# A change to a kernel

A Trainium2 kernel in raw Bass. Each change is traced through the code before it is run; then its result is given, and at the end why.

## The inputs

The reference program's inputs, by name, type and shape:

~~~text
x: float32 [1, 256, 512]
ctx_512: float32 [1, 4096, 128]
L0_xattn_Wq: float32 [2048, 512]
L0_xattn_w_kc_q: float32 [16, 128, 384]
L0_xattn_w_kc_kv: float32 [16, 128, 128]
L0_xattn_W_qr: float32 [16, 384, 64]
L0_xattn_W_kr: float32 [16, 128, 64]
L0_xattn_Wo: float32 [512, 2048]
L0_attn_Wqa: float32 [512, 128]
L0_attn_Wqb: float32 [128, 1536]
L0_attn_Wkva: float32 [512, 192]
L0_attn_Wkvb: float32 [128, 1024]
L0_attn_Wo: float32 [512, 512]
L0_ffn_router_w: float32 [32, 512]
L0_ffn_e_bias: float32 [32]
L0_ffn_W_gate: float32 [32, 512, 256]
L0_ffn_W_up: float32 [32, 512, 256]
L0_ffn_W_down: float32 [32, 256, 512]
L0_ffn_shared_gate: float32 [512, 512]
L0_ffn_shared_up: float32 [512, 512]
L0_ffn_shared_down: float32 [512, 512]
~~~

## The kernel

This version passes the check below. Parts that the changes do not touch are left out, as marked.

~~~python
from contextlib import ExitStack
import numpy as np
import concourse.bass as bass
from concourse import mybir
F32 = mybir.dt.float32
BF16 = mybir.dt.bfloat16
ACT = mybir.ActivationFunctionType
ALU = mybir.AluOpType
AX = mybir.AxisListType
P = 128
T = 256
TT = T // P
D = 512
DC = D // P
L = 4096
LT = L // P
H = 16
NPAIR = H // 2
K = 128
CQ = 384
R = 64
GROUP = 4
SLOTS = 2 * LT // GROUP
HALF = SLOTS // 2
VW = 2 * K + 1
CW = K + 1
NH2 = 16
PE2, NOPE = 64, 32
QW = PE2 + NOPE
V2 = 32
E = 32
FI = 256
FC = FI // P
CAP = 10
SLOT = 32
GE = P // SLOT
NG = E // GE
W_GU = DC * 2 * FI
W_EXP = W_GU + FC * D
RING = 13
RING_LOW, RING_MID = 8, 11
TRIOS = (NG + 2) // 3
QK_BUFS, SM_BUFS = 4, 5
SH_EARLY = 3
XPW = E * CAP + SLOT - CAP
ROUTE_GROUPS, TOP_GROUPS, TOP_EXPERTS, ROUTE_SCALE = 8, 3, 4, 2.5
NEG = -3.0e38
FILL = 3.0e38
EPS = 1e-5
C_ID, C_MASK, C_EARLY, C_ONES, C_IOTA, C_COS, C_SIN = 0, 128, 512, 640, 768, 784, 1040
C_END = 1296
W_PAIR = DC * 2 * K + (CQ // P) * 2 * K + (CQ // P) * 2 * R
CHUNKS = L // 512
MAXIMA = CHUNKS * TT
def plan(first, after):
    keys = [(1, c, c if first else 2 * c - 4) for c in range(0 if first else 2, CHUNKS)]
    keys += [(2, c, SLOTS - 4 + c) for c in range(2)] if after else []
    at = [2, 3, 4, 4, 5, 6, 6, 7, 8, 8, 9, 10, 10, 11, 12, 13] if first else [None, None, *range(BIAS_SLOT)]
    maxima = [(1, m, slot) for m, slot in enumerate(at) if slot is not None]
    maxima += [(2, m, BIAS_SLOT + m) for m in range(2)] if after else []
    return [[[(d, n) for d, n, slot in what if slot == s] for what in (keys, maxima)] for s in range(SLOTS)]
BIAS_SLOT = SLOTS - 2
ENTRY, STEADY, LAST_BUT_ONE, LAST = plan(True, True), plan(False, True), plan(False, False), [[[], []]] * SLOTS
# ... lines 64 to 85 left out
ROPE_AFTER = 3 * (DC + 2) - 1
PER_ROPE = 7
PER_STEP = 2
BEFORE = before_loop()
PAIR_BUFS = 6
def expert(k):
    trio, r = k // GE // 3, k // GE % 3
    each = min(3, NG - 3 * trio)
    return 12 * trio + each * (k % GE) + r
def wait(eng, sem, value):
    if isinstance(value, int) and value <= 0:
        return
    eng.wait_ge(sem, value)
def wait_apart(eng, sem, value, passed):
    if not isinstance(value, int):
        eng.wait_ge(sem, value)
        eng.sem_inc(passed, 1)
    else:
        wait(eng, sem, value)
def layer(nc, a, out):
    with ExitStack() as ctx:
        def sb(name, shape, dt=F32):
            return ctx.enter_context(nc.sbuf_tensor(name, shape, dt))
        def ps(name, cols):
            return ctx.enter_context(nc.psum_tensor(name, [P, cols], F32))
        def sem(name):
            return ctx.enter_context(nc.semaphore(name))
        top = [0]
        arena = sb("arena", [P, 53200])
        def cut(cols, at=None):
            o = top[0] if at is None else at
            if at is None:
                top[0] += cols
            return arena[:, o:o + cols]
# ... lines 120 to 128 left out
        k2 = cut(L).bitcast(BF16).rearrange("p (j l) -> p j l", j=2)
        p_f = cut(2048).rearrange("p (b n) -> p b n", b=2)
        p_hi = cut(1024).bitcast(BF16).rearrange("p (b n) -> p b n", b=2)
        p_lo = cut(1024).bitcast(BF16).rearrange("p (b n) -> p b n", b=2)
        q_at = top[0]
        q1_all = cut(H * T // 2).bitcast(BF16).rearrange("p (h s) -> p h s", h=H)
# ... lines 135 to 225 left out
        b_mm, b_copied, qhk_mm, qhk_copied, q_mm, qhi_done, qlo_done = (
            sem(n) for n in ("b_mm", "b_copied", "qhk_mm", "qhk_copied", "q_mm", "qhi_done", "qlo_done"))
        s_scores, s_phi, s_pf, s_hi, s_pv, s_out = (
            sem(n) for n in ("s_scores", "s_phi", "s_pf", "s_hi", "s_pv", "s_out"))
        s_plo = [sem(n) for n in ("s_plo_even", "s_plo_odd")]
        s_kmm, s_khi, s_kfree, s_mmm, s_mfree = (sem(n) for n in ("s_kmm", "s_khi", "s_kfree", "s_mmm", "s_mfree"))
        s_mx, s_negm, s_tmm, s_bias, s_rsum = (sem(n) for n in ("s_mx", "s_negm", "s_tmm", "s_bias", "s_rsum"))
        k_copied = [[sem(f"k_copied{j}{half}") for half in range(2)] for j in range(2)]
        q_copied = [sem(f"q_copied{j}") for j in range(2)]
        qmax_copied, next_copied = sem("qmax_copied"), sem("next_copied")
        ctx_done = sem("ctx_done")
        ct_mm, ct_copied, lat_mm, lat_copied, o1_mm, x1_done = (
# ... lines 238 to 253 left out
        sh_mm, sh_silu, sh_done, gu_mm, gu_silu, hid_done, hT_mm, hT_copied, y_mm, y_copied, comb_mm, x3_done = (
            sem(n) for n in ("sh_mm", "sh_silu", "sh_done", "gu_mm", "gu_silu", "hid_done", "hT_mm", "hT_copied",
                             "y_mm", "y_copied", "comb_mm", "x3_done"))
        sp_passed, pool_passed = sem("sp_passed"), sem("pool_passed")
        block = ctx.enter_context(nc.Block())
        @block.sync
        def _(sp):
            sp.dma_start(x, a["x"].rearrange("a (s p) d -> p (a s) d", p=P)).then_inc(ld_x, 16)
            sp.dma_start(const, a["const"]).then_inc(ld_const, 16)
            def load_pair(n):
                if n >= PAIR_BUFS:
                    sp.wait_ge(b_mm, 2 * (n - PAIR_BUFS + 1))
                sp.dma_start(w_pair[:, n % PAIR_BUFS, :], a["w_pair"][n]).then_inc(ld_pair[n % PAIR_BUFS], 16)
            def load_context(n):
                t = slice(8 * n, 8 * n + 8)
                sp.dma_start(ctx_in[:, t, :], a["ctx"][:, t, :]).then_inc(ld_ctx[n], 16)
                sp.dma_start(rope[:, t], a["rope"][:, t]).then_inc(ld_ctx[n], 16)
# ... lines 271 to 280 left out
            def copy_keys(q):
                def keys_of(j, half):
                    src, c = slice(R * j, R * j + R), slice(L // 2 * half, L // 2 * (half + 1))
                    wait_apart(sp, s_kfree, q * CHUNKS + CHUNKS // 2 * (half + 1), sp_passed)
                    wait_apart(sp, s_scores, (q - 1) * SLOTS + HALF * j + HALF // 2 * (half + 1), sp_passed)
                    sp.dma_start(k1[0:R, j, c], k_hi[src, c]).then_inc(k_copied[j][half], 16)
                    sp.dma_start(k1[R:2 * R, j, c], k_lo[src, c]).then_inc(k_copied[j][half], 16)
                    sp.dma_start(k2[0:R, j, c], k_hi[src, c]).then_inc(k_copied[j][half], 16)
                def queries_of(j):
                    wait_apart(sp, s_scores, (q - 1) * SLOTS + HALF * (j + 1), sp_passed)
                    sp.dma_start(q1[:, j, :], q1_all[:, bass.ds(q * 2 + j, 1), :].rearrange("p a s -> p (a s)")).then_inc(q_copied[j], 16)
                    sp.dma_start(q2[0:R, j, :], q2_all[0:R, bass.ds(q * 2 + j, 1), :].rearrange("p a s -> p (a s)")).then_inc(q_copied[j], 16)
                keys_of(0, 0)
                queries_of(0)
                keys_of(1, 0)
                keys_of(0, 1)
                keys_of(1, 1)
                queries_of(1)
            sp.wait_ge(qhi_done, 2)
            sp.wait_ge(qlo_done, 2)
            copy_keys(0)
            sp.wait_ge(qhi_done, H)
            sp.wait_ge(qlo_done, H)
            sp.dma_start(w_a, a["w_a"]).then_inc(ld_wa, 16)
            sp.dma_start(w_router, a["w_router"]).then_inc(ld_router, 16)
            sp.dma_start(bias_e, a["e_bias"].partition_broadcast(P)).then_inc(ld_bias, 16)
            sp.dma_start(wkv, a["w_kv"]).then_inc(ld_wkv, 16)
            sp.dma_start(wo1, a["w_o1"]).then_inc(ld_wo1, 16)
            with sp.Fori(1, NPAIR) as q:
                copy_keys(q)
            sp.wait_ge(s_pv, NPAIR * SLOTS)
            sp.dma_start(w_qb, a["w_qb"]).then_inc(ld_qb, 16)
            sp.dma_start(w_kvb, a["w_kvb"]).then_inc(ld_kvb, 16)
            sp.wait_ge(ctx_done, H)
            sp.dma_start(wo2, a["w_o2"]).then_inc(ld_wo2, 16)
            def load_expert(k, part, done):
                sp.dma_start(ring[k % RING][:, part], a["w_exp"][expert(k)][:, part]).then_inc(done[k % RING], 16)
            gate_up, down = slice(0, W_GU), slice(W_GU, W_EXP)
            def load_whole(k):
                load_expert(k, gate_up, ld_gu)
                load_expert(k, down, ld_down)
            for k in range(RING_LOW):
                load_whole(k)
            sp.wait_ge(o1_mm, H + 1)
            for k in range(RING_LOW, RING_MID):
                load_whole(k)
            sp.wait_ge(q2_mm, NH2)
            sp.dma_start(sh_in, a["w_shared_in"].rearrange("p (i n c k) -> p i n c k", i=DC, n=2, c=DC)).then_inc(ld_shared[0], 16)
            sp.wait_ge(pT_mm, NH2)
            load_whole(RING_MID)
            sp.wait_ge(x2_mm, TT)
            sp.dma_start(sd, a["w_shared_out"].rearrange("p (c n) -> p c n", c=DC)).then_inc(ld_shared[1], 16)
            sp.wait_ge(sh_mm, SH_EARLY)
            load_whole(RING_MID + 1)
            for g in range((E - RING + GE - 1) // GE):
                new = range(RING + GE * g, min(RING + GE * (g + 1), E))
                sp.wait_ge(gu_mm, g + 1)
                for k in new:
                    load_expert(k, gate_up, ld_gu)
                sp.wait_ge(y_mm, g + 1)
                for k in new:
                    load_expert(k, down, ld_down)
            for s in range(TT):
                sp.wait_ge(x3_done, s + 1)
                sp.dma_start(out.rearrange("a (s p) d -> p (a s) d", p=P)[:, s, :], x[:, s, :]).then_inc(stored, 16)
            sp.wait_ge(stored, TT * 16)
        @block.gpsimd
        def _(pool):
            for n in range(4):
                pool.wait_ge(ld_ctx[n], 32)
                wait(pool, kr_done, n - 1)
                t = slice(8 * n, 8 * n + 8)
                for half in range(2):
                    sin = rope[:, t, 1, 32 * half:32 * half + 32].unsqueeze(3).to_broadcast([P, 8, 32, 2])
                    o = slice(64 * half, 64 * half + 64)
                    i = slice(64 - 64 * half, 128 - 64 * half)
                    nc.gpsimd.tensor_tensor(kr2[:, n % 2, :, o].rearrange("p t (i e) -> p t i e", e=2),
                                            ctx_in[:, t, i].rearrange("p t (i e) -> p t i e", e=2),
                                            sin, ALU.mult).then_inc(rot_done, 1)
            def bring(q):
                wait_apart(pool, s_mmm, q * MAXIMA, pool_passed)
                nc.gpsimd.tensor_copy(q_max, q1_all[:, bass.ds(q * 2, 2), :]).then_inc(qmax_copied, 1)
                nc.gpsimd.tensor_copy(wkr_now[:, 0, :], wkr_hi[:, bass.ds(q * P, P)]).then_inc(qmax_copied, 1)
                nc.gpsimd.tensor_copy(wkr_now[:, 1, :], wkr_lo[:, bass.ds(q * P, P)]).then_inc(qmax_copied, 1)
            def bring_next(q):
                if not (isinstance(q, int) and q == 2):
                    wait_apart(pool, s_mmm, (q - 1) * MAXIMA + 2, pool_passed)
                nc.gpsimd.tensor_copy(q_max_next, q1_all[:, bass.ds(q * 2, 2), :]).then_inc(next_copied, 1)
                nc.gpsimd.tensor_copy(wkr_next[:, 0, :], wkr_hi[:, bass.ds(q * P, P)]).then_inc(next_copied, 1)
                nc.gpsimd.tensor_copy(wkr_next[:, 1, :], wkr_lo[:, bass.ds(q * P, P)]).then_inc(next_copied, 1)
            def low_part(p, s):
                wait_apart(pool, s_pf, p * SLOTS + s + 1, pool_passed)
                wait_apart(pool, s_pv, p * SLOTS + s - 1, pool_passed)
                nc.gpsimd.tensor_tensor(p_lo[:, s % 2, :], p_f[:, s % 2, :], p_hi[:, s % 2, :], ALU.subtract).then_inc(s_plo[0], 1)
            pool.wait_ge(qhi_done, 2)
            pool.wait_ge(wkr_split, 2)
            bring(0)
            pool.wait_ge(kr_done, 4)
            pool.wait_ge(qmax_copied, 3)
            one2 = float(np.array([0x3F803F80], np.uint32).view(np.float32)[0])
            nc.gpsimd.memset(arena[R:R + 1, k2_at:k2_at + L], one2).then_inc(ones_done, 1)
            pool.wait_ge(ones_done, 1)
            def normalise(h):
                o = ctx_all[:, :, bass.ds(h, 1), :].rearrange("p s a d -> p (s a) d")
                wait_apart(pool, s_rsum, h + 1, pool_passed)
                nc.gpsimd.tensor_tensor(o, raw[:, :, 0:K], rsum.unsqueeze(2).to_broadcast([P, TT, K]), ALU.mult).then_inc(ctx_done, 1)
            pool.wait_ge(qhi_done, H)
            bring(1)
            def body(p, after=True):
                for s in range(0, SLOTS, 2):
                    if s == 0 and not (isinstance(p, int) and p == 0):
                        normalise(p * 2 - 1)
                    if s == HALF:
                        normalise(p * 2)
                    low_part(p, s)
                    if after and s == 4:
                        bring_next(p + 2)
                    if after and s == BIAS_SLOT - 2:
                        bring(p + 2)
            body(0)
            with pool.Fori(1, NPAIR - 2) as p:
                body(p)
            body(NPAIR - 2, after=False)
            body(NPAIR - 1, after=False)
            normalise(H - 1)
            for h in range(NH2):
                pool.wait_ge(q2_turned, 2 * h + 2)
                q = qk[0:PE2, h % QK_BUFS, 0:T]
                nc.gpsimd.tensor_tensor(q, q, rope_b[0:PE2, h % 2, :], ALU.add).then_inc(q2_done, 1)
            pool.wait_ge(pT_mm, NH2)
            pool.wait_ge(q2_done, NH2)
            nc.gpsimd.memset(ow, 0.0).then_inc(cleared, 1)
            pool.wait_ge(x2_mm, TT)
            nc.gpsimd.memset(xpT[:, :, E * CAP:XPW], 0.0).then_inc(cleared, 1)
            pool.wait_ge(xp_mm, DC)
            pool.wait_ge(ow_done, 2 * TT)
            nc.gpsimd.memset(hT, 0.0).then_inc(cleared, 1)
        @block.scalar
        def _(act):
            def std(n):
                m = mv.rearrange("p (s c) -> p s c", c=4)
                for s in range(TT):
                    act.wait_ge(ln_var, TT * (n - 1) + s + 1)
                    nc.scalar.activation(m[:, s, 2:3], m[:, s, 1:2], ACT.Sqrt).then_inc(ln_std, 1)
                for s in range(TT):
                    act.wait_ge(ln_tr, TT * (n - 1) + s + 1)
                    nc.scalar.copy(xnT[:, :, P * s:P * s + P], psE[s].rearrange("p (c s) -> p c s", c=DC)).then_inc(ln_T, 1)
            std(1)
            def rope_high(n):
                act.wait_ge(kr_done, n + 1)
                nc.scalar.copy(vx[:, 8 * n:8 * n + 8, 0:K], kr[:, n % 2]).then_inc(vhi_done, 1)
                act.wait_ge(krT_done, n + 1)
                nc.scalar.copy(kt_hi[:, 1024 * n:1024 * n + 1024], psS[0][:, :]).then_inc(kthi_done, 1)
                if n == 2:
                    act.wait_ge(ld_wkr, 16)
                    nc.scalar.copy(wkr_hi, wkr_in).then_inc(wkr_split, 1)
            def query(what, h):
                if what == "hk":
                    act.wait_ge(qhk_mm, h + 1)
                    wait(act, q_mm, h - 1)
                    nc.scalar.copy(qhk[:, h % 2, :], psO[h % 2][:, 0:T]).then_inc(qhk_copied, 1)
                elif what == "b":
                    act.wait_ge(b_mm, h + 1)
                    nc.scalar.copy(b_dup[:, h % 2, :].rearrange("p (a r) -> p a r", a=2),
                                   psF[h % 2][:, 0:R].unsqueeze(1).to_broadcast([P, 2, R])).then_inc(b_copied, 1)
                else:
                    act.wait_ge(q_mm, h + 1)
                    nc.scalar.copy(q1_all[:, h, :], psF[h % 2][:, T:2 * T]).then_inc(qhi_done, 1)
            def keys_high(q, c):
                act.wait_ge(s_kmm, q * CHUNKS + c + 1)
                if c % (CHUNKS // 2) == 0:
                    wait(act, k_copied[0][c // (CHUNKS // 2)], q * 48)
                    wait(act, k_copied[1][c // (CHUNKS // 2)], q * 48)
                bank = psE[c % 2] if isinstance(q, int) and q == 0 else psO[1]
                nc.scalar.copy(k_hi[:, 512 * c:512 * c + 512], bank[:, :]).then_inc(s_khi, 1)
            def body(p, todo):
                for s in range(SLOTS):
                    t = p * SLOTS + s
                    act.wait_ge(s_scores, t + 1)
                    wait(act, s_hi, t - 1)
                    wait(act, s_plo[s % 2], p * HALF + s // 2)
                    nc.scalar.activation(p_hi[:, s % 2, :], psS[s % 2][:, :], ACT.Exp).then_inc(s_phi, 1)
                    nc.scalar.activation(p_f[:, s % 2, :], psS[s % 2][:, :], ACT.Exp).then_inc(s_pf, 1)
                    for d, c in todo[s][0]:
                        keys_high(p + d, c)
            for what, n, *rest in BEFORE:
                if what == "rope":
                    rope_high(n)
                elif what == "k":
                    keys_high(0, n)
                elif what not in "mt" and (what != "hk" or rest[0] == DC - 1):
                    query(what, n)
            body(0, ENTRY)
            with act.Fori(1, NPAIR - 2) as p:
                body(p, STEADY)
            body(NPAIR - 2, LAST_BUT_ONE)
            body(NPAIR - 1, LAST)
            for h in range(H):
                act.wait_ge(ct_mm, h + 1)
                wait(act, lat_mm, h - 1)
                nc.scalar.copy(ctxT[:, h % 2, :], psS[0][:, 512 * (h % 2):512 * (h % 2) + T]).then_inc(ct_copied, 1)
            std(2)
            act.wait_ge(qa_mm, 1)
            nc.scalar.copy(qa, psA[0][:, 0:T]).then_inc(qa_copied, 1)
            act.wait_ge(qa_mm, 2)
            nc.scalar.copy(ckv, psA[1][:, 0:T]).then_inc(qa_copied, 1)
            def nope_part(h):
                act.wait_ge(nope_mm, h // 4 + 1)
                wait(act, s2_mm, h - QK_BUFS + 1)
                nc.scalar.copy(qk[PE2:QW, h % QK_BUFS, :], psA[1][NOPE * (h % 4):NOPE * (h % 4 + 1), :]).then_inc(qk_copied, 1)
                if h == 0:
                    for st in range(TT):
                        act.wait_ge(v_mm, st + 1)
                        nc.scalar.copy(v2[:, st, :], psF[st][:, :]).then_inc(v_copied, 1)
            def exps(h):
                m = sm[:, h % SM_BUFS, :]
                act.wait_ge(s2_max, h + 1)
                nc.scalar.activation(m[:, 0:P], m[:, 0:P], ACT.Exp, bias=negm2[:, h, 0:1],
                                     accum_out=sums2[:, 0, h:h + 1]).then_inc(s2_exp, 1)
                nc.scalar.activation(m[:, P:3 * P], m[:, P:3 * P], ACT.Exp, bias=negm2[:, h, 1:2],
                                     accum_out=sums2[:, 1, h:h + 1]).then_inc(s2_exp, 1)
            def weights_back(h):
                act.wait_ge(pT_mm, h + 1)
                wait(act, o2_mm, h - 1)
                nc.scalar.copy(pT[:, h % 2, :], psA[0][:, 0:3 * P]).then_inc(pT_copied, 1)
# ... lines 506 to 517 left out
            def group_silu(g):
                act.wait_ge(gu_mm, g + 1)
                wait(act, hT_mm, g - 1)
                nc.scalar.activation(hid[:, g % 2, :], psF[g % 2][:, 0:FI], ACT.Silu).then_inc(gu_silu, 1)
            def group_back(g):
                act.wait_ge(hT_mm, g + 1)
                if g == 0:
                    act.wait_ge(cleared, 3)
                wait(act, y_mm, g - 2)
                o = CAP * (g % 3)
                nc.scalar.copy(hT[:, g % 3].rearrange("p c (j n) -> p (c j) n", j=GE)[:, :, o:o + CAP],
                               psE[g % 2][:, 0:FI].rearrange("p (j n) -> p j n", n=SLOT)[:, :, 0:CAP]).then_inc(hT_copied, 1)
            def shared_silu(i):
                act.wait_ge(sh_mm, i + 1)
                nc.scalar.activation(hs[:, i, :], sh_bank[i][:, 0:T], ACT.Silu).then_inc(sh_silu, 1)
# ... lines 533 to 548 left out
        @block.vector
        def _(dve):
            def low_query(h):
                dve.wait_ge(qhi_done, h + 1)
                nc.vector.tensor_tensor(q2_all[0:R, h, :], psF[h % 2][0:R, T:2 * T], q1_all[0:R, h, :], ALU.subtract).then_inc(qlo_done, 1)
            steps = [0]
            def link(ins):
                steps[0] += 1
                ins.then_inc(dve_step, 1)
                dve.wait_ge(dve_step, steps[0])
            def moments(n, s):
                st = bn[:, 6 * s:6 * s + 6]
                m = mv[:, 4 * s:4 * s + 4]
                link(nc.vector.bn_stats(st, x[:, s, :]))
                link(nc.vector.bn_aggr(m[:, 0:2], st))
                nc.vector.tensor_scalar_add(m[:, 1:2], m[:, 1:2], EPS).then_inc(ln_var, 1)
            def normalised(n, s):
                m = mv[:, 4 * s:4 * s + 4]
                dve.wait_ge(ln_std, TT * (n - 1) + s + 1)
                link(nc.vector.reciprocal(m[:, 3:4], m[:, 2:3]))
                nc.vector.tensor_scalar(xn[:, s, :], x[:, s, :], m[:, 0:1], m[:, 3:4],
                                        ALU.subtract, ALU.mult).then_inc(ln_xn, 1)
            def residual(s, bank, done):
                nc.vector.tensor_tensor(x[:, s, :], bank[:, :], x[:, s, :], ALU.add).then_inc(done, 1)
                dve.wait_ge(done, s + 1)
            dve.wait_ge(ld_x, 16)
            for s in range(TT):
                moments(1, s)
            for s in range(TT):
                normalised(1, s)
            dve.wait_ge(ld_const, 16)
            nc.vector.tensor_copy(ident_b, ident).then_inc(ident_done, 1)
            link(nc.vector.memset(vx[:, :, K:K + 1], 1.0))
            def rope_rows(n):
                t = slice(8 * n, 8 * n + 8)
                dve.wait_ge(ld_ctx[n], 32)
                wait(dve, vhi_done, n - 1)
                wait(dve, krT_done, n - 1)
                link(nc.vector.tensor_tensor(kr[:, n % 2].rearrange("p t (i e) -> p t i e", e=2),
                                             ctx_in[:, t, :].rearrange("p t (i e) -> p t i e", e=2),
                                             rope[:, t, 0, :].unsqueeze(3).to_broadcast([P, 8, 64, 2]), ALU.mult))
                dve.wait_ge(rot_done, 2 * n + 2)
                nc.vector.tensor_tensor(kr[:, n % 2], kr[:, n % 2], kr2[:, n % 2], ALU.add).then_inc(kr_done, 1)
            def rope_low(n):
                t = slice(8 * n, 8 * n + 8)
                dve.wait_ge(vhi_done, n + 1)
                nc.vector.tensor_tensor(vx[:, t, K + 1:VW], kr[:, n % 2], vx[:, t, 0:K], ALU.subtract).then_inc(vlo_done, 1)
                dve.wait_ge(vlo_done, n + 1)
                dve.wait_ge(kthi_done, n + 1)
                nc.vector.tensor_tensor(kt_lo[:, 1024 * n:1024 * n + 1024], psS[0][:, :],
                                        kt_hi[:, 1024 * n:1024 * n + 1024], ALU.subtract).then_inc(ktlo_done, 1)
                if n == 2:
                    dve.wait_ge(wkr_split, 1)
                    nc.vector.tensor_tensor(wkr_lo, wkr_in, wkr_hi, ALU.subtract).then_inc(wkr_split, 1)
            def keys_low(q, c):
                dve.wait_ge(s_khi, q * CHUNKS + c + 1)
                bank = psE[c % 2] if isinstance(q, int) and q == 0 else psO[1]
                nc.vector.tensor_tensor(k_lo[:, 512 * c:512 * c + 512], bank[:, :], k_hi[:, 512 * c:512 * c + 512], ALU.subtract).then_inc(s_kfree, 1)
            def maximum(q, m):
                c, st = m // TT, m % TT
                dve.wait_ge(s_mmm, q * MAXIMA + m + 1)
                nc.vector.reduce_max(maxes[:, :, st, c], psM[:, :].rearrange("p (j n) -> p j n", j=2), AX.X).then_inc(s_mfree, 1)
                if m == MAXIMA - 1:
                    dve.wait_ge(s_mfree, q * MAXIMA + MAXIMA)
                    nc.vector.reduce_max(mx4, maxes.rearrange("p j s c -> p (j s) c"), AX.X).then_inc(s_mx, 1)
                    dve.wait_ge(s_mx, q + 1)
                    nc.vector.tensor_scalar_mul(negm, mx4, -1.0).then_inc(s_negm, 1)
            def bias_rows(q):
                wait(dve, s_scores, q * SLOTS)
                dve.wait_ge(s_tmm, q + 1)
                nc.vector.tensor_copy(q2[R:R + 1, :, :], psO[1][R:R + 1, :].rearrange("p (j s) -> p j s", j=2)).then_inc(s_bias, 1)
            def head_out(p, j):
                hd = p * 2 + j
                dve.wait_ge(s_pv, hd * HALF + HALF)
                wait(dve, ctx_done, hd)
                nc.vector.tensor_copy(raw, psC).then_inc(s_out, 1)
                dve.wait_ge(s_out, hd + 1)
                nc.vector.reciprocal(rsum, raw[:, :, K]).then_inc(s_rsum, 1)
            def body(p, todo):
                for s in range(SLOTS):
                    t = p * SLOTS + s
                    if s == 0 and not (isinstance(p, int) and p == 0):
                        head_out(p - 1, 1)
                    if s == HALF:
                        head_out(p, 0)
                    keys, maxima = todo[s]
                    if s == BIAS_SLOT and todo is not LAST:
                        bias_rows(p + 1)
                    for d, m in maxima[0:1]:
                        maximum(p + d, m)
                    if s % 2:
                        dve.wait_ge(s_pf, t + 1)
                        wait(dve, s_pv, t - 1)
                        nc.vector.tensor_tensor(p_lo[:, s % 2, :], p_f[:, s % 2, :], p_hi[:, s % 2, :], ALU.subtract).then_inc(s_plo[1], 1)
                    for d, c in keys:
                        keys_low(p + d, c)
                    for d, m in maxima[1:2]:
                        maximum(p + d, m)
            for what, n, *rest in BEFORE:
                if what == "e":
                    low_query(n)
                    if n == 0:
                        rope_rows(0)
                elif what == "rope":
                    if n < 3:
                        rope_rows(n + 1)
                    rope_low(n)
                elif what == "k":
                    keys_low(0, n)
                elif what == "m":
                    maximum(0, n)
                elif what == "t":
                    bias_rows(0)
            body(0, ENTRY)
            with dve.Fori(1, NPAIR - 2) as p:
                body(p, STEADY)
            body(NPAIR - 2, LAST_BUT_ONE)
            body(NPAIR - 1, LAST)
            head_out(NPAIR - 1, 1)
            for h in range(H):
                dve.wait_ge(lat_mm, h + 1)
                wait(dve, o1_mm, h - 1)
                nc.vector.tensor_copy(latT[:, h % 2, :], psA[h % 2][:, 0:T]).then_inc(lat_copied, 1)
            for s in range(TT):
                dve.wait_ge(o1_mm, H + s)
                residual(s, psO[s], x1_done)
                moments(2, s)
            for s in range(TT):
                normalised(2, s)
            cos2, sin2 = const[:, C_COS:C_COS + T], const[:, C_SIN:C_SIN + T]
            def turn(out_ap, bank, b, done):
                nc.vector.tensor_tensor(out_ap, bank[0:PE2, 0:T], cos2[0:PE2, :], ALU.mult).then_inc(done, 1)
                nc.vector.tensor_tensor(rope_b[0:PE2, b, :], bank[PE2:P, 0:T], sin2[PE2:P, :], ALU.mult).then_inc(done, 1)
            dve.wait_ge(kpe_mm, 1)
            kpe = qk[0:PE2, 0, T:2 * T]
            turn(kpe, psO[0], 0, kpe_turned)
            dve.wait_ge(kpe_turned, 2)
            nc.vector.tensor_tensor(kpe, kpe, rope_b[0:PE2, 0, :], ALU.add).then_inc(kpe_done, 1)
            dve.wait_ge(kpe_done, 1)
            scale = float(np.float32(1.0) / np.sqrt(np.float32(QW)))
            for h in range(NH2 + 1):
                if h < NH2:
                    dve.wait_ge(q2_mm, h + 1)
                    wait(dve, s2_mm, h - QK_BUFS + 1)
                    wait(dve, q2_done, h - 1)
                    turn(qk[0:PE2, h % QK_BUFS, 0:T], psE[h % 2], h % 2, q2_turned)
                if h:
                    g = h - 1
                    m = sm[:, g % SM_BUFS, :]
                    dve.wait_ge(s2_mm, h)
                    wait(dve, pT_mm, g - SM_BUFS + 1)
                    link(nc.vector.scalar_tensor_tensor(m, psF[g % 2][:, 0:3 * P], scale, const[:, C_MASK:C_MASK + 3 * P], ALU.mult, ALU.add))
                    nc.vector.tensor_reduce(negm2[:, g, 0:1], m[:, 0:P], AX.X, ALU.max, negate=True)
                    nc.vector.tensor_reduce(negm2[:, g, 1:2], m[:, P:3 * P], AX.X, ALU.max, negate=True).then_inc(s2_max, 1)
            dve.wait_ge(s2_exp, 2 * NH2)
            link(nc.vector.reciprocal(rsum2.rearrange("p s h -> p (s h)"), sums2.rearrange("p s h -> p (s h)")))
            dve.wait_ge(o2_mm, NH2)
            for st in range(TT):
                nc.vector.tensor_tensor(xn[:, st, :].rearrange("p (h v) -> p h v", h=NH2), psO[st][:, :].rearrange("p (h v) -> p h v", h=NH2),
                                        rsum2[:, st, :].unsqueeze(2).to_broadcast([P, NH2, V2]), ALU.mult).then_inc(o2_done, 1)
            for s in range(TT):
                dve.wait_ge(x2_mm, s + 1)
                residual(s, psA[s], x2_done)
                moments(3, s)
                normalised(3, s)
            def te(i):
                return small[i].rearrange("p (t e) -> p t e", t=TT)
            def first(out_ap, v, width, count, top8, left):
                n, spare = slice(0, width), 8 - count
                for t in range(TT):
                    link(nc.vector.max(top8[:, t, :], v[:, t, n]))
                link(nc.vector.memset(top8[:, :, count:8], FILL))
                for t in range(TT):
                    link(nc.vector.match_replace(left[:, t, 0:width + spare], top8[:, t, :], v[:, t, 0:width + spare], NEG))
                return nc.vector.tensor_scalar(out_ap, left[:, :, n], NEG, None, ALU.is_equal)
            pad_g = wide[:, 0:32].rearrange("p (t n) -> p t n", t=TT)
            pad_e = wide[:, 32:112].rearrange("p (t n) -> p t n", t=TT)
            left = wide[:, 112:192].rearrange("p (t n) -> p t n", t=TT)
            top8 = small[1][:, 0:16].rearrange("p (t n) -> p t n", t=TT)
            link(nc.vector.memset(wide[:, 0:112], FILL))
            dve.wait_ge(sig_exp, 1)
            dve.wait_ge(ld_bias, 16)
            sc, scb, sel = te(2), te(3), te(4)
            link(nc.vector.tensor_scalar_add(small[0], small[0], 1.0))
# ... lines 733 to 770 left out
                    nc.vector.tensor_tensor(ow[:, t, SLOT * rows * (e0 // 12):SLOT * rows * (e0 // 12) + SLOT * rows].rearrange("p (j n) -> p j n", n=SLOT)[:, :, 0:width].rearrange("p j (r s) -> p j r s", s=CAP),
                                            oh[:, t, CAP * e0:CAP * (e0 + n)].rearrange("p (j r s) -> p j r s", j=rows, s=CAP),
                                            te(5)[:, t, e0:e0 + n].rearrange("p (j r) -> p j r", j=rows).unsqueeze(3).to_broadcast([P, rows, width // CAP, CAP]), ALU.mult).then_inc(ow_done, 1)
            def shared_product(i):
                dve.wait_ge(sh_silu, i + 1)
                nc.vector.tensor_tensor(hs[:, i, :], sh_bank[i][:, T:2 * T], hs[:, i, :], ALU.mult).then_inc(sh_done, 1)
            for i in range(SH_EARLY):
                shared_product(i)
            def summed(trio):
                dve.wait_ge(y_mm, min(3 * trio + 3, NG))
                wait(dve, comb_mm, trio - 1)
                nc.vector.tensor_copy(y[:, trio % 2, :], psA[trio % 2][:, :]).then_inc(y_copied, 1)
            for g in range(NG):
                dve.wait_ge(gu_silu, g + 1)
                nc.vector.tensor_tensor(hid[:, g % 2, :], psF[g % 2][:, FI:2 * FI], hid[:, g % 2, :], ALU.mult).then_inc(hid_done, 1)
                if g == 0:
                    for i in range(SH_EARLY, DC):
                        shared_product(i)
                if g and g % 3 == 0:
                    summed(g // 3 - 1)
            summed(TRIOS - 1)
            for s in range(TT):
                dve.wait_ge(comb_mm, TRIOS + s)
                nc.vector.tensor_tensor(x[:, s, :], psO[s][:, :], x[:, s, :], ALU.add).then_inc(x3_done, 1)
        @block.tensor
        def _(pe):
            mm = nc.tensor.matmul
            def xn_transposes(n):
                for s in range(TT):
                    pe.wait_ge(ln_xn, TT * (n - 1) + s + 1)
                    for c in range(DC):
                        last = nc.tensor.transpose(psE[s][:, P * c:P * c + P], xn[:, s, P * c:P * c + P], ident)
                    last.then_inc(ln_tr, 1)
            pe.wait_ge(ld_const, 16)
            xn_transposes(1)
            pe.wait_ge(ln_T, 1 * TT)
            def rope_transposes(n):
                pe.wait_ge(kr_done, n + 1)
                wait(pe, ktlo_done, n)
                for i in range(8):
                    last = nc.tensor.transpose(psS[0][:, P * i:P * i + P], kr[:, n % 2, i, :], ident)
                last.then_inc(krT_done, 1)
            def query(what, h, c=0):
                n, j = h // 2, h % 2
                w = w_pair[:, n % PAIR_BUFS, :]
                wq = w[:, 0:DC * 2 * K].rearrange("p (c k) -> p c k", c=DC)
                wk = w[:, DC * 2 * K:DC * 2 * K + 3 * 2 * K].rearrange("p (c k) -> p c k", c=3)
                wr = w[:, DC * 2 * K + 3 * 2 * K:W_PAIR].rearrange("p (c r) -> p c r", c=3)
                if what == "hk":
                    if c == 0:
                        pe.wait_ge(ld_pair[n % PAIR_BUFS], 16 * (n // PAIR_BUFS + 1))
                        wait(pe, qhk_copied, h - 1)
                    last = mm(psO[h % 2][:, 0:T], wq[:, c, K * j:K * j + K], xnT[:, c, :], start=c == 0, stop=c == DC - 1)
                    if c == DC - 1:
                        last.then_inc(qhk_mm, 1)
                elif what == "b":
                    wait(pe, qlo_done, h - 1)
                    wait(pe, qhi_done, h - 1)
                    for c in range(3):
                        last = mm(psF[h % 2][:, 0:R], wk[:, c, K * j:K * j + K], wr[:, c, R * j:R * j + R], start=c == 0, stop=c == 2)
                    last.then_inc(b_mm, 1)
                else:
                    pe.wait_ge(b_copied, h + 1)
                    pe.wait_ge(qhk_copied, h + 1)
                    mm(psF[h % 2][:, T:2 * T], b_dup[:, h % 2, :], qhk[:, h % 2, :], start=True, stop=True).then_inc(q_mm, 1)
            def keys(q, c):
                first = isinstance(q, int) and q == 0
                bank = psE[c % 2] if first else psO[1]
                wait(pe, s_kfree, q * CHUNKS + c - (1 if first else 0))
                w = wkr_now
                if isinstance(q, int) and q < 2:
                    if c == 0:
                        pe.wait_ge(qmax_copied, q * 3 + 3)
                        wait(pe, s_bias, q)
                elif c < 2:
                    w = wkr_next
                    if c == 0:
                        pe.wait_ge(next_copied, q * 3 - 3)
                elif c == 2:
                    pe.wait_ge(qmax_copied, q * 3 + 3)
                    pe.wait_ge(s_bias, q)
                n = slice(512 * c, 512 * c + 512)
                mm(bank[:, :], w[:, 0, :], kt_hi[:, n], start=True, stop=False)
                mm(bank[:, :], w[:, 0, :], kt_lo[:, n], start=False, stop=False)
                mm(bank[:, :], w[:, 1, :], kt_hi[:, n], start=False, stop=True).then_inc(s_kmm, 1)
            def maximum(q, m):
                c, st = m // TT, m % TT
                wait(pe, s_mfree, q * MAXIMA + m)
                if st == 0:
                    pe.wait_ge(s_khi, q * CHUNKS + c + 1)
                queries_of = q_max if c >= 1 or isinstance(q, int) and q < 2 else q_max_next
                for j in range(2):
                    r = slice(R * j, R * j + R)
                    last = mm(psM[:, 512 * j:512 * j + 512], queries_of[r, j, P * st:P * st + P], k_hi[r, 512 * c:512 * c + 512], start=True, stop=True)
                last.then_inc(s_mmm, 1)
            def bias(q, after):
                pe.wait_ge(s_negm, q + 1)
                if not (isinstance(q, int) and q == 0):
                    pe.wait_ge(s_kfree, q * CHUNKS + CHUNKS + (2 if after else 0))
                for j in range(2):
                    for st in range(TT):
                        last = mm(psO[1][R:R + 1, T * j + P * st:T * j + P * st + P], negm[:, TT * j + st:TT * j + st + 1], ident_b, start=True, stop=True)
                last.then_inc(s_tmm, 1)
            def scores(p, s):
                if s == SLOTS:
                    p, s = p + 1, 0
                j, g = s // HALF, s % HALF
                wait(pe, s_pf, p * SLOTS + s - 1)
                if g == 0:
                    pe.wait_ge(k_copied[j][0], p * 48 + 48)
                    pe.wait_ge(q_copied[j], p * 32 + 32)
                    if j == 0:
                        pe.wait_ge(s_bias, p + 1)
                if g == HALF // 2:
                    pe.wait_ge(k_copied[j][1], p * 48 + 48)
                for i in range(GROUP):
                    l = slice(P * (GROUP * g + i), P * (GROUP * g + i) + P)
                    o = psS[s % 2][:, T * i:T * i + T]
                    mm(o, k1[:, j, l], q1[:, j, :], start=True, stop=False)
                    last = mm(o, k2[0:R + 1, j, l], q2[0:R + 1, j, :], start=False, stop=True)
                last.then_inc(s_scores, 1)
            def context_hi(p, s):
                g, t = s % HALF, p * SLOTS + s
                pe.wait_ge(s_phi, t + 1)
                if g == 0:
                    wait(pe, s_out, p * 2 + s // HALF)
                for i in range(GROUP):
                    for st in range(TT):
                        ph = p_hi[:, s % 2, T * i + P * st:T * i + P * st + P]
                        mm(psC[:, st, :], ph, vx[:, GROUP * g + i, 0:CW], start=g == 0 and i == 0 and st == 0, stop=False, skip_group_check=True)
                        last = mm(psC[:, st, 0:K], ph, vx[:, GROUP * g + i, CW:VW], start=False, stop=False, skip_group_check=True)
                last.then_inc(s_hi, 1)
            def context_lo(p, s):
                g = s % HALF
                pe.wait_ge(s_plo[s % 2], p * HALF + s // 2 + 1)
                for i in range(GROUP):
                    for st in range(TT):
                        last = mm(psC[:, st, :], p_lo[:, s % 2, T * i + P * st:T * i + P * st + P], vx[:, GROUP * g + i, 0:CW],
                                  start=False, stop=g == HALF - 1 and i == GROUP - 1, skip_group_check=True)
                last.then_inc(s_pv, 1)
            def body(p, todo):
                for s in range(SLOTS):
                    key_steps, maxima = todo[s]
                    if s < SLOTS - 1:
                        scores(p, s + 1)
                    elif todo is not LAST:
                        scores(p, SLOTS)
                    if s % 2 == 0 and s:
                        context_lo(p, s - 1)
                    if s == 0 and not (isinstance(p, int) and p == 0):
                        context_lo(p - 1, SLOTS - 1)
                    if s == BIAS_SLOT and todo is not LAST:
                        bias(p + 1, todo is not LAST_BUT_ONE)
                    for d, m in maxima[0:1]:
                        maximum(p + d, m)
                    for d, c in key_steps:
                        keys(p + d, c)
                    context_hi(p, s)
                    for d, m in maxima[1:2]:
                        maximum(p + d, m)
                    if s % 2:
                        context_lo(p, s - 1)
            for what, n, *rest in BEFORE:
                if what == "rope":
                    rope_transposes(n)
                elif what == "k":
                    if n == 0:
                        pe.wait_ge(ktlo_done, 4)
                        pe.wait_ge(kthi_done, 4)
                        pe.wait_ge(vlo_done, 4)
                        pe.wait_ge(ident_done, 1)
                    keys(0, n)
                elif what == "m":
                    maximum(0, n)
                elif what == "t":
                    bias(0, False)
                else:
                    query(what, n, *rest)
            pe.wait_ge(qlo_done, H)
            pe.wait_ge(ones_done, 1)
            scores(0, 0)
# ... lines 952 to 955 left out
            body(NPAIR - 1, LAST)
            context_lo(NPAIR - 1, SLOTS - 1)
            pe.wait_ge(ctx_done, H)
            pe.wait_ge(s_out, H)
# ... lines 960 to 993 left out
            def values():
                for st in range(TT):
                    mm(psF[st][:, :], ckv[:, P * st:P * st + P], w_vb, start=True, stop=True).then_inc(v_mm, 1)
            def queries(h):
                if h == 0:
                    pe.wait_ge(ld_qb, 16)
                if h % 4 == 0:
                    wait(pe, qk_copied, h)
                    w = slice(NOPE * h, NOPE * (h + 4))
                    mm(psA[1][:, 0:T], w_qn[:, w], qa, start=True, stop=True)
                    mm(psA[1][:, T:2 * T], w_kn[:, w], ckv, start=True, stop=True).then_inc(nope_mm, 1)
                wait(pe, q2_turned, 2 * h - 2)
                mm(psE[h % 2][:, 0:T], w_qb[:, h, :], qa, start=True, stop=True).then_inc(q2_mm, 1)
            def scores2(h):
                if h == 0:
                    pe.wait_ge(kpe_spread, 1)
                    pe.wait_ge(v_copied, TT)
                pe.wait_ge(q2_done, h + 1)
                pe.wait_ge(qk_copied, h + 1)
                wait(pe, s2_max, h - 1)
                q, k = qk[0:QW, h % QK_BUFS, 0:T], qk[0:QW, h % QK_BUFS, T:2 * T]
                mm(psF[h % 2][:, 0:P], q[:, 0:P], k[:, 0:P], start=True, stop=True)
                mm(psF[h % 2][:, P:3 * P], q[:, P:T], k, start=True, stop=True).then_inc(s2_mm, 1)
            def transposes2(h):
                pe.wait_ge(s2_exp, 2 * h + 2)
                wait(pe, pT_copied, h)
                for i in range(3):
                    last = nc.tensor.transpose(psA[0][:, P * i:P * i + P], sm[:, h % SM_BUFS, P * i:P * i + P], ident)
                last.then_inc(pT_mm, 1)
            def values2(h):
                pe.wait_ge(pT_copied, h + 1)
                w = slice(V2 * h, V2 * h + V2)
                mm(psO[0][:, w], pT[:, h % 2, 0:P], v2[:, 0, w], start=True, stop=True)
                mm(psO[1][:, w], pT[:, h % 2, P:2 * P], v2[:, 0, w], start=True, stop=False)
                mm(psO[1][:, w], pT[:, h % 2, 2 * P:3 * P], v2[:, 1, w], start=False, stop=True).then_inc(o2_mm, 1)
# ... lines 1029 to 1057 left out
            def shared_hidden(i):
                if i == 0:
                    pe.wait_ge(ld_shared[0], 16)
                for n in range(2):
                    for c in range(DC):
                        last = mm(sh_bank[i][:, T * n:T * n + T], sh_in[:, i, n, c, :], xnT[:, c, :], start=c == 0, stop=c == DC - 1)
                last.then_inc(sh_mm, 1)
            def shared_out(i):
                if i == 0:
                    pe.wait_ge(ld_shared[1], 16)
                    pe.wait_ge(sh_done, DC)
                for st in range(TT):
                    mm(psO[st][:, :], hs[:, i, P * st:P * st + P], sd[:, i, :], start=i == 0, stop=False)
# ... lines 1071 to 1085 left out
            def weights_by_slot():
                pe.wait_ge(ow_done, 2 * TT)
                for trio in range(TRIOS):
                    for st in range(TT):
                        o = T * trio + P * st
                        last = nc.tensor.transpose(psM[:, o:o + P], ow[:, st, P * trio:P * trio + P], ident)
                last.then_inc(owT_mm, 1)
            pe.wait_ge(xp_copied, DC)
            def gate_up(g):
# ... lines 1095 to 1099 left out
                for c in range(DC):
                    if c == DC - 1 and g:
                        hidden_back(g - 1)
                    for j in range(GE):
# ... lines 1104 to 1108 left out
            def hidden_back(g):
                pe.wait_ge(hid_done, g + 1)
                wait(pe, hT_copied, g - 1)
                for c in range(FC):
                    last = nc.tensor.transpose(psE[g % 2][:, P * c:P * c + P], hid[:, g % 2, P * c:P * c + P], ident)
                last.then_inc(hT_mm, 1)
            def down(g):
# ... lines 1116 to 1123 left out
                for c in range(FC):
                    for j in range(GE):
                        k = GE * g + j
                        o = 2 * FI * DC + D * c
                        last = mm(psA[trio % 2][SLOT * j:SLOT * j + SLOT, :], hT[:, g % 3, c, SLOT * j:SLOT * j + SLOT], ring[k % RING][:, o:o + D],
                                  start=g % 3 == 0 and c == 0, stop=(g % 3 == 2 or g == NG - 1) and c == FC - 1, skip_group_check=True)
                last.then_inc(y_mm, 1)
            def combine(trio):
                pe.wait_ge(y_copied, trio + 1)
                for st in range(TT):
                    last = mm(psO[st][:, :], owT[:, trio, P * st:P * st + P], y[:, trio % 2, :], start=False, stop=trio == TRIOS - 1)
                    if st == TT - 1 or trio == TRIOS - 1:
                        last.then_inc(comb_mm, 1)
# ... lines 1137 to 1140 left out
            for g in range(1, NG):
                gate_up(g)
                if g % 3 == 1 and g > 1:
                    combine(g // 3 - 1)
                down(g - 1)
# ... lines 1146 to 1171 left out
def rows(w, parts=P):
    return np.asarray(w).reshape(-1, parts, w.shape[1]).transpose(1, 0, 2)
# ... lines 1174 to 1207 left out
def kernel(**inputs):
    import concourse.bacc as bacc
    from concourse.bass_utils import run_bass_kernel_spmd
    nc = bacc.Bacc("TRN2", target_bir_lowering=False, num_devices=1)
    arrays = lay_out(inputs)
    aps = {n: nc.dram_tensor(n, v.shape, F32, kind="ExternalInput").ap() for n, v in arrays.items()}
    out = nc.dram_tensor("out", (1, T, D), F32, kind="ExternalOutput").ap()
    layer(nc, aps, out)
    r = run_bass_kernel_spmd(nc, [arrays], core_ids=[0])
    return r.results[0]["out"]
~~~

## The check

Each version is built for the chip and then run in the instruction-level simulator with its race detector on. The run must end, and the outputs must be finite and agree with the reference within bounds. A version can fail by a data race, a semaphore race, a deadlock, NaN or inf, wrong values, a read of memory that it has not written, or a refusal by the build. The simulator fills memory that was never written with NaN and refuses most reads of bytes that still belong to an earlier tile.

## Change 1, to the kernel above

~~~diff
--- before.py
+++ after.py
@@ -368,10 +368,6 @@
                 nc.gpsimd.tensor_copy(q_max_next, q1_all[:, bass.ds(q * 2, 2), :]).then_inc(next_copied, 1)
                 nc.gpsimd.tensor_copy(wkr_next[:, 0, :], wkr_hi[:, bass.ds(q * P, P)]).then_inc(next_copied, 1)
                 nc.gpsimd.tensor_copy(wkr_next[:, 1, :], wkr_lo[:, bass.ds(q * P, P)]).then_inc(next_copied, 1)
-            def low_part(p, s):
-                wait_apart(pool, s_pf, p * SLOTS + s + 1, pool_passed)
-                wait_apart(pool, s_pv, p * SLOTS + s - 1, pool_passed)
-                nc.gpsimd.tensor_tensor(p_lo[:, s % 2, :], p_f[:, s % 2, :], p_hi[:, s % 2, :], ALU.subtract).then_inc(s_plo[0], 1)
             pool.wait_ge(qhi_done, 2)
             pool.wait_ge(wkr_split, 2)
             bring(0)
@@ -392,7 +388,6 @@
                         normalise(p * 2 - 1)
                     if s == HALF:
                         normalise(p * 2)
-                    low_part(p, s)
                     if after and s == 4:
                         bring_next(p + 2)
                     if after and s == BIAS_SLOT - 2:
@@ -636,10 +631,9 @@
                         bias_rows(p + 1)
                     for d, m in maxima[0:1]:
                         maximum(p + d, m)
-                    if s % 2:
-                        dve.wait_ge(s_pf, t + 1)
-                        wait(dve, s_pv, t - 1)
-                        nc.vector.tensor_tensor(p_lo[:, s % 2, :], p_f[:, s % 2, :], p_hi[:, s % 2, :], ALU.subtract).then_inc(s_plo[1], 1)
+                    dve.wait_ge(s_pf, t + 1)
+                    wait(dve, s_pv, t - 1)
+                    nc.vector.tensor_tensor(p_lo[:, s % 2, :], p_f[:, s % 2, :], p_hi[:, s % 2, :], ALU.subtract).then_inc(s_plo[s % 2], 1)
                     for d, c in keys:
                         keys_low(p + d, c)
                     for d, m in maxima[1:2]:
@@ -858,6 +852,8 @@
                 wait(pe, s_mfree, q * MAXIMA + m)
                 if st == 0:
                     pe.wait_ge(s_khi, q * CHUNKS + c + 1)
+                if m == TT and not (isinstance(q, int) and q < 2):
+                    pe.wait_ge(qmax_copied, q * 3 + 3)
                 queries_of = q_max if c >= 1 or isinstance(q, int) and q < 2 else q_max_next
                 for j in range(2):
                     r = slice(R * j, R * j + R)
~~~

### Trace

1. The diff, hunk by hunk.
   - Hunk 1 deletes `low_part` on Pool: its waits on `s_pf` and `s_pv`, its write of `p_lo[:, 0]`, and its increment of `s_plo[0]`.
   - Hunk 2 deletes the call `low_part(p, s)` for even `s` in Pool's `body`.
   - Hunk 3 makes DVE subtract in every slot, writing `p_lo[:, s % 2]` and incrementing `s_plo[s % 2]`.
   - Hunk 4 adds a PE wait in `maximum` at `m == TT` (2) for `q` of 2 and up: `qmax_copied >= q * 3 + 3`.

2. Counts of `s_plo`. SLOTS is 16 and HALF is 8. DVE gives each parity 8 increments per body. `context_lo(0, 0)` needs `s_plo[0] >= 1`, `context_lo(0, 15)` needs `s_plo[1] >= 8`, and `context_lo(3, 6)` needs `s_plo[0] >= 28`, which is 24 from three bodies plus slots 0, 2, 4, 6. At the end both reach 64, and `context_lo(7, 15)` asks for 64. Each semaphore has one incrementing engine, so no other increment can meet a wait.

3. Buffers of the moved subtract. ACT writes `p_hi` and `p_f` in slot t, and DVE reads them after `s_pf >= t + 1`. ACT's next write to that half waits for `s_plo[s % 2] >= p * HALF + s // 2`: for s = 2 that is 1, the subtract of slot 0. DVE overwrites `p_lo` after `s_pv >= t - 1`. PE's low products run in slot order: lo(0) at the end of slot 1, lo(1) in slot 2, lo(2) at the end of slot 3. A count of t - 1 therefore covers lo(t - 2), the last reader of that half. Operands are SBUF tensors starting at partition 0, and DVE already ran this form in odd slots.

4. Can DVE's added work close a cycle in an ordinary slot? Take s = 4 of body 0.
   - PE does `scores(5)` (needs `s_pf >= 4`), lo(3) (DVE slot 3), maximum 2, keys 4 (`s_kfree >= 12`, met in DVE slot 3), high product 4, maximum 3.
   - DVE does maximum 2, then low(4), which waits for `s_pf >= 5` and `s_pv >= 3`. Scores 4 were issued in PE slot 3, and ACT's slot 4 needs `s_hi >= 3` and low(2). The third low product, lo(2), ends PE slot 3.
   - DVE then takes keys 4 and maximum 3. Maximum 3 on PE needs `s_mfree >= 19`, given by DVE's maximum 2 earlier in the same slot.
   Nothing ahead of low(4) on DVE needs low(4). PE's lo(4) stands at the end of slot 5, and DVE reaches low(4) without it.

5. Slots 8, 14 and 0 have more on DVE before the subtract.
   - Slot 8: `head_out(p, 0)` needs lo(7), which PE issues early in slot 8 after low(7), and `ctx_done >= 2p`, from `normalise(2p - 1)`.
   - Slot 14: `bias_rows(p + 1)` needs `s_scores >= 16(p + 1)`, met by `scores(p, 15)` in PE slot 14, gated by `s_pf >= 16p + 14`, slot 13's exponentials. It also needs `s_tmm`. PE's `bias` waits for `s_negm` from maximum 15 in DVE slot 13, and for `s_kfree`, whose two extra chunks fall in slots 12 and 13. Neither depends on low(14).
   - Slot 0 of the next body: `head_out(p - 1, 1)` needs lo(15), issued in PE slot 0 before maximum 2, and low(15) comes earlier on DVE. `ctx_done >= 2p - 1` comes from `normalise(2p - 2)`, which Pool runs before `bring`.
   No circular wait appears, and body 7 carries only `head_out` beside the subtracts.

6. What did Pool's old queue position order? After `bring(p + 2)` at s = 12 came low_part(14), and PE's lo(14) waited for it. That ordered `q_max` ahead of the next body. In body 1, maxima index 2 sits at slot 0, issued before `keys(2, 2)`, whose own wait on `qmax_copied` would be too late. Does anything now order `maximum(2, 2)` behind `bring(2)`? The new line does: `pe.wait_ge(qmax_copied, q * 3 + 3)` asks for 9, and `bring(0)`, `bring(1)`, `bring(2)` supply 3 each. Later maxima follow on PE's queue. For q = 7 the count is 24, and body 5 runs `bring(7)`, the eighth. For q = 1, `keys(1, 0)` waits for 6 before any maximum.

7. Could that wait hang? `bring(q)` in body q - 2 waits for `s_mmm >= 16q`. Maximum 15 of q - 1 is in slot 13 of that body, before the new wait in slot 0 of body q - 1. Pool's preceding `normalise(2(q - 2))` needs `s_rsum` from slot 8. All are earlier work.

8. Does Pool now overwrite too early? `bring(p + 2)` keeps its wait for all 16 maxima of p + 1, which also follow all reads of `wkr_now` through `s_khi` and `s_kmm`. `bring_next(p + 2)` keeps `s_mmm >= 16(p + 1) + 2`, after both maxima that read `q_max_next` and both key products that read `wkr_next`. Readers of new values wait for `next_copied >= 3q - 3`: 3 for q = 2, supplied in body 0.

9. `bring_next(2)` has no wait of its own and loses the earlier `s_pf >= 5`. Its sources `q1_all` and the `wkr` halves are complete after `qhi_done >= H` and `wkr_split >= 2`. Its destinations are cut in left-out lines, so an alias with setup storage cannot be excluded by address. Preceding waits remain: `qhi_done >= H` follows every query product, and `bring(1)` asks for `s_mmm >= 16`, after key products that waited for `ktlo_done`, `kthi_done` and `vlo_done` of 4. Setup readers of pair weights, `kr` and `ctx_in` are covered by these. No printed line shows a conflict.

10. `normalise` once stood behind Pool's subtracts. It still waits for `s_rsum >= h + 1`; DVE refills `raw` only after `ctx_done >= hd`. Its `ctx_all` write comes after the head's products, and PE later waits for `ctx_done >= H`. The Trainium skill's GPSIMD page says Pool instructions do not order cores against each other; the copies in `bring` do not read one another's outputs, so the deleted instructions are not missed there.

11. PSUM is unaffected by the subtract. Bank `psO[1]` passes from keys to bias through `s_kfree` and back at `keys(q, 2)` through `s_bias >= q`. The moved early maximum touches `psM`, whose reuse waits for `s_mfree`.

12. Weighing: the riskiest access is `maximum(q, 2)` reading `q_max` at slot 0, and the new `qmax_copied` wait closes it with exact counts. The unseen placement behind `bring_next(2)` is the leftover doubt. No cycle or unordered access was found, so the forecast is a pass.

Verdict before the run: it passes the check (chance of passing: 90 in 100).

### Result

The version passed the check. It also gave the right result on a Trainium2 chip.

## Why change 1 passed

A near version failed with a data race:

~~~text
RaceCondition: Single-core race (core 0)
READ(arena) without proper synchronization with prior op WRITE(arena) which is Pool instruction #25, but this READ is only synchronized with Pool instructions through #23.
Prior Instruction I-322 :  PL TensorCopy wait:S[s_mmm]>=32 out=[dt.bfloat16@arena_set+97088:[[106400, 128], [1, 512]]] in=[dt.bfloat16@arena_set+50208:[[106400, 128], [1, 512]]]  update:S[qmax_copied]++1
[cut]
~~~

From that version to this one:

~~~diff
--- before.py
+++ after.py
@@ -853,4 +853,6 @@
                 if st == 0:
                     pe.wait_ge(s_khi, q * CHUNKS + c + 1)
+                if m == TT and not (isinstance(q, int) and q < 2):
+                    pe.wait_ge(qmax_copied, q * 3 + 3)
                 queries_of = q_max if c >= 1 or isinstance(q, int) and q < 2 else q_max_next
                 for j in range(2):
~~~

The easiest place to break was `maximum(2, 2)`, the first index in slot 0 of body 1, which reads `q_max`. PE issues it before `keys(2, 2)`, so the `qmax_copied` wait inside `keys` comes too late. In the passing kernel Pool ran `low_part(p, s)` at s = 14, behind `bring(p + 2)` at s = 12, and PE's `context_lo` of slot 14 waited for that subtract. Moving the subtract to DVE removed this ordering.

The near version lacks only the two added PE lines. Its message names a Pool TensorCopy with `wait:S[s_mmm]>=32`, 512 elements wide, that increments `qmax_copied`. In the code that is the first copy of `bring(2)`, since 2 * MAXIMA = 32 and the `wkr_now` copies are 128 wide. The reader is not named; likely it is `maximum(2, 2)`.

`pe.wait_ge(qmax_copied, q * 3 + 3)` asks for 9 at q = 2, the total after `bring(0)`, `bring(1)` and `bring(2)`; PE's later maxima follow on its queue. The deciding rule, that a cross-engine read needs a wait covering the write, is in the message. The Trainium skill's big-picture page likewise says that engines synchronize only through semaphores.

The trace in hindsight. Step 6 decided it: it found that `low_part(14)` had ordered `bring(p + 2)` ahead of the next body's maxima, and that the new wait restores this. Its counts recompute: 9 at q = 2 and 24 at q = 7, where body 5 runs the eighth `bring`. Step 2's 28 and 64 and step 4's 12 and 19 also hold. One wording is false: step 11 speaks of a "moved early maximum", but the change moves no maximum, it only adds a wait to `maximum(q, 2)`. The point about `psM` and `s_mfree` stands. Step 9 rested on left-out lines, the cut of `q_max_next` and `wkr_next`. The race-detected pass reports no conflict there in the simulator, and the chip gave the right result; that settles no address by itself.

To carry over. When an instruction moves from one engine's queue to another, list what stood before it on the old queue and check that every reader of those earlier writes, here `q_max`, still has a wait placed before its first read.
